# A change to a kernel

A Trainium2 kernel in Tile. Each change is traced through the code before it is run; then its result is given, and at the end why.

## The inputs

The reference program's inputs, by name, type and shape:

~~~text
x: float32 [4, 256, 256]
ctx_2048: float32 [4, 256, 256]
mask_BxS2_bk0: bool [4, 256]
L0_attn_Wq: float32 [256, 2048]
L0_attn_bq: float32 [2048]
L0_attn_Wk: float32 [256, 512]
L0_attn_bk: float32 [512]
L0_attn_Wv: float32 [256, 512]
L0_attn_bv: float32 [512]
L0_attn_Wo: float32 [2048, 256]
L0_attn_bo: float32 [256]
L0_ffn_c_fc: float32 [256, 1024]
L0_ffn_c_proj: float32 [256, 1024]
L1_attn_w_q: float32 [256, 256]
L1_attn_w_k: float32 [256, 256]
L1_attn_w_v: float32 [256, 256]
L1_attn_w_o: float32 [256, 256]
L1_xattn_wq: float32 [256, 256]
L1_xattn_bq: float32 [256]
L1_xattn_wkv: float32 [512, 256]
L1_xattn_bkv: float32 [512]
L1_xattn_wp: float32 [256, 256]
L1_xattn_bp: float32 [256]
L1_ffn_w1: float32 [1024, 256]
L1_ffn_b1: float32 [1024]
L1_ffn_w2: float32 [256, 1024]
L1_ffn_b2: float32 [256]
L2_attn_Wq: float32 [256, 256]
L2_attn_Wk: float32 [64, 256]
L2_attn_Wv: float32 [64, 256]
L2_attn_Wo: float32 [256, 256]
L2_ffn_router_w: float32 [8, 256]
L2_ffn_w1: float32 [8, 256, 64]
L2_ffn_w2: float32 [8, 64, 256]
L2_ffn_w3: float32 [8, 256, 64]
L3_attn_W_in: float32 [256, 1024]
L3_attn_conv_w: float32 [512, 1, 3]
L3_attn_conv_b: float32 [512]
L3_attn_W_x: float32 [512, 160]
L3_attn_W_dt: float32 [128, 512]
L3_attn_b_dt: float32 [512]
L3_attn_A_log: float32 [512, 16]
L3_attn_D: float32 [512]
L3_attn_W_out: float32 [512, 256]
L3_xattn_ln_w: float32 [256]
L3_xattn_ln_b: float32 [256]
L3_xattn_wq: float32 [2048, 256]
L3_xattn_wq_scale: float32 []
L3_xattn_q_in_scale: float32 [256]
L3_xattn_wqx: float32 [2048, 256]
L3_xattn_wqx_scale: float32 []
L3_xattn_qx_in_scale: float32 [256]
L3_xattn_wk: float32 [1024, 256]
L3_xattn_wk_scale: float32 []
L3_xattn_k_in_scale: float32 [256]
L3_xattn_wv: float32 [1024, 256]
L3_xattn_wv_scale: float32 []
L3_xattn_v_in_scale: float32 [256]
L3_xattn_w_kv_x: float32 [2048, 256]
L3_xattn_qln_w: float32 [128]
L3_xattn_qln_b: float32 [128]
L3_xattn_kln_w: float32 [128]
L3_xattn_kln_b: float32 [128]
L3_xattn_qxln_w: float32 [128]
L3_xattn_qxln_b: float32 [128]
L3_xattn_kxln_w: float32 [128]
L3_xattn_kxln_b: float32 [128]
L3_xattn_wproj: float32 [256, 4096]
L3_xattn_proj_w_scale: float32 []
L3_xattn_proj_in_scale: float32 []
L3_xattn_proj_smooth: float32 [4096]
L3_ffn_norm_w: float32 [256]
L3_ffn_router_w: float32 [32, 256]
L3_ffn_w1: float32 [32, 256, 256]
L3_ffn_w2: float32 [32, 128, 256]
L3_ffn_sg: float32 [256, 256]
L3_ffn_su: float32 [256, 256]
L3_ffn_sd: float32 [256, 256]
~~~

## The kernel

This version passes the check below. Parts that the changes do not touch are left out, as marked.

~~~python
import math
from contextlib import ExitStack
import numpy as np
import concourse.bass as bass
import concourse.tile as tile
from concourse import bass_isa, mybir
from concourse.masks import make_identity
from concourse._compat import with_exitstack
F32 = mybir.dt.float32
BF16 = mybir.dt.bfloat16
FP8 = mybir.dt.float8e4
I32 = mybir.dt.int32
U32 = mybir.dt.uint32
U8 = mybir.dt.uint8
AF = mybir.ActivationFunctionType
ALU = mybir.AluOpType
AX = mybir.AxisListType
P = 128
B = 4
S = 256
D = 256
NT = B * S // P
NEG = -1e30
ROUND = 12582912.0
class Kern:
    def __init__(self, tc, ctx, a):
        self.tc, self.nc, self.ctx, self.a = tc, tc.nc, ctx, a
        self.n = 0
        self.flip = 0
        pool = lambda name, **kw: ctx.enter_context(tc.tile_pool(name=name, **kw))
        self.cp = pool("const", bufs=1)
        self.wp = pool("weights", bufs=4)
        self.ps = pool("psum", bufs=1, space=bass.MemoryType.PSUM)
        self.work = None
    def t(self, shape, dtype=F32, tag=None, bufs=None, pool=None):
        self.n += 1
        name = f"{tag or 'c'}_{self.n}"
        kw = {} if bufs is None else {"bufs": bufs}
        return (pool or self.work).tile(list(shape), dtype, tag=tag or name, name=name, **kw)
    def const(self, shape, dtype=F32):
        return self.t(shape, dtype, pool=self.cp)
    def bank(self, tag="mm", dtype=F32):
        n = 512 if dtype == F32 else 1024
        return self.t([P, n], dtype, tag, {"mm": 4, "tr": 2, "acc": 2}[tag], self.ps)
    def wslot(self):
        return Slot(self.t([P, 4096], F32, "w", None, self.wp))
    def load(self, out, in_):
        self.nc.sync.dma_start(out, in_)
    def evict(self, out, in_):
        self.flip ^= 1
        if self.flip:
            self.nc.vector.tensor_copy(out, in_)
        else:
            self.nc.scalar.copy(out, in_)
    def evict_scale(self, out, in_, scale):
        self.flip ^= 1
        if self.flip:
            self.nc.vector.tensor_scalar_mul(out, in_, scale)
        else:
            self.nc.scalar.mul(out, in_, scale)
    def evict_affine(self, out, in_, scale, bias):
        self.flip ^= 1
        if self.flip:
            self.nc.vector.tensor_scalar(out, in_, scale, bias, ALU.mult, ALU.add)
        else:
            self.nc.scalar.activation(out, in_, AF.Identity, bias=bias, scale=scale)
    def rsqrt(self, x, eps, tag="rs"):
        nc, v = self.nc, self.nc.vector
# ... lines 69 to 76 left out
        for _ in range(3):
# ... lines 78 to 81 left out
    def stats(self, mv, x):
        n = x.shape[-1]
        k = -(-n // 512)
        st = self.t([P, k, 6], F32, "bnst", 4)
        for i in range(k):
            self.nc.vector.bn_stats(st[:, i, :], x[:, i * 512 : min(n, (i + 1) * 512)])
        self.nc.vector.bn_aggr(mv, st.rearrange("p k s -> p (k s)"))
    def layernorm(self):
        nc = self.nc
        for h in range(2):
            mv = self.t([P, 4, 2], F32, "lnmv", 2)
            for i in range(4):
                self.stats(mv[:, i, :], self.X[:, 4 * h + i, :])
            r = self.rsqrt(mv[:, :, 1], 1e-5, "ln")
            for i in range(4):
                t = 4 * h + i
                nc.vector.tensor_scalar(
                    self.XN[:, t, :], self.X[:, t, :], mv[:, i, 0:1], r[:, i : i + 1],
                    ALU.subtract, ALU.mult,
                )
    def to_features(self, out, src, evict=None):
        for h in range(2):
            for c in range(2):
                b = self.bank("tr")
                for i in range(4):
                    self.nc.tensor.transpose(
                        b[:, i * P : (i + 1) * P],
                        src[:, 4 * h + i, c * P : (c + 1) * P], self.identf,
                    )
                (evict or (lambda c, o, s: self.evict(o, s)))(
                    c, out[:, c, h * 512 : (h + 1) * 512], b
                )
    def transpose_bf(self, out, blocks):
        b = self.bank("tr", BF16)
        for i, s in enumerate(blocks):
            self.nc.tensor.transpose(b[:, i * P : (i + 1) * P], s, self.identb)
        self.evict(out, b[:, : len(blocks) * P])
    def add_rows(self, t, ps, scale=None):
        x = self.X[:, t, :]
        if scale is None:
            self.nc.vector.tensor_add(x, ps, x)
        else:
            self.nc.vector.scalar_tensor_tensor(x, ps, scale, x, ALU.mult, ALU.add)
    def add_bias(self, bc):
        for t in range(NT):
            self.nc.gpsimd.tensor_tensor(self.X[:, t, :], self.X[:, t, :], bc, ALU.add)
    def to_e4m3fn(self, q, v, tag="q8", bufs=2):
        ve = self.nc.vector
        n = v.shape[1]
        a8 = self.t([P, n], FP8, tag + "a", bufs)
        b8 = self.t([P, n], FP8, tag + "b", bufs)
        c = self.t([P, n], BF16, tag + "c", bufs)
        ve.tensor_scalar(a8, v, 240.0, -240.0, ALU.min, ALU.max, saturate=False)
        ve.tensor_scalar(b8, v, 0.5, None, ALU.mult, saturate=False)
        ve.tensor_scalar(c, b8, 120.0, -120.0, ALU.min, ALU.max)
        ve.tensor_tensor(c, b8, c, ALU.subtract)
        ve.scalar_tensor_tensor(q, c, 2.0, a8, ALU.mult, ALU.add)
# ... lines 139 to 143 left out
        sums = self.t([P, 1], F32, "tsum", 2)
# ... lines 145 to 155 left out
    def round_to(self, out, x, scale, tmp):
        v = self.nc.vector
        v.tensor_scalar(tmp, x, scale, ROUND, ALU.mult, ALU.add)
        v.tensor_scalar_sub(out, tmp, ROUND)
    def row_quant(self, x, num, eps, tag="rq"):
        v = self.nc.vector
        s = self.t([P, 2], F32, tag, 4)
        v.tensor_reduce(s[:, 0:1], x, AX.X, ALU.max, apply_absolute_value=True)
        v.tensor_scalar(s[:, 0:1], s[:, 0:1], 1.0 / num, eps / num, ALU.mult, ALU.max)
        v.reciprocal(s[:, 1:2], s[:, 0:1])
        return s[:, 0:1], s[:, 1:2]
    def setup(self):
        nc, a = self.nc, self.a
        self.X = self.const([P, NT, D])
        self.XN = self.const([P, NT, D])
        self.XNT = self.const([P, 2, B * S])
        self.C = self.const([P, NT, D])
        self.CT = self.const([P, 2, B * S])
        for h in range(2):
            s = slice(4 * h, 4 * h + 4)
            self.load(self.X[:, s, :], a["x"].rearrange("(t p) d -> p t d", p=P)[:, s, :])
        self.identf = self.const([P, P])
        make_identity(nc, self.identf)
        self.identb = self.const([P, P], BF16)
        nc.vector.tensor_copy(self.identb, self.identf)
        self.ones = self.const([P, P])
        nc.vector.memset(self.ones, 1.0)
        zero = self.const([P, P])
        nc.vector.memset(zero, 0.0)
        cm = self.const([P, P])
        nc.gpsimd.affine_select(
            cm, zero, pattern=[[-1, P]], compare_op=ALU.is_ge, fill=NEG, base=0,
            channel_multiplier=1,
        )
        self.causal = self.const([P, P], BF16)
        nc.vector.tensor_copy(self.causal, cm)
        self.sm = {}
        for name in SMALL:
            self.sm[name] = self.const(a[name].shape)
            nc.scalar.dma_start(self.sm[name], a[name])
    def load_ctx(self):
        self.load(self.C, self.a["ctx"].rearrange("(t p) d -> p t d", p=P))
    def exp_rows(self, sc, sums, widths=(S, S), scale=1.0):
        nc = self.nc
        mx = self.t([P, 2], F32, "smx", 4)
        pr = self.t([P, 2, S], F32, "prob", 3)
        if widths[0] == widths[1]:
            nc.vector.tensor_reduce(mx, sc, AX.X, ALU.max, negate=True)
        else:
            for t in range(2):
                nc.vector.tensor_reduce(
                    mx[:, t : t + 1], sc[:, t, : widths[t]], AX.X, ALU.max, negate=True
                )
        if scale != 1.0:
            nc.vector.tensor_scalar_mul(mx, mx, scale)
        for t in range(2):
            w = widths[t]
            nc.scalar.activation(
                pr[:, t, :w], sc[:, t, :w], AF.Exp, bias=mx[:, t : t + 1], scale=scale,
                accum_out=sums[:, t : t + 1],
            )
        return pr
    def probs_T(self, pr, ri):
        nc = self.nc
        dg = self.t([P, 2, P], F32, "diag", 3)
        for t in range(2):
            nc.gpsimd.tensor_scalar(dg[:, t, :], self.identf, ri[:, t : t + 1], 1.0, ALU.mult, ALU.mult)
        tb = self.bank("tr")
# ... lines 224 to 227 left out
        pt = self.t([P, 2, S], F32, "pt", 2)
        self.evict(pt.rearrange("p c s -> p (c s)"), tb)
        return pt
    def out_proj(self, t, o, w):
        nc = self.nc
        b = self.bank("tr")
        for c in range(2):
            nc.tensor.transpose(b[:, c * P : (c + 1) * P], o[:, c * P : (c + 1) * P], self.identf)
        oT = self.t([P, 2 * P], F32, "oT", 2)
        self.evict(oT, b[:, : 2 * P])
        ps = self.bank()
        for c in range(2):
            nc.tensor.matmul(ps[:, :D], oT[:, c * P : (c + 1) * P], w[:, c, :], start=c == 0, stop=c == 1)
        self.add_rows(t, ps[:, :D])
class Slot:
    def __init__(self, tile_):
        self.tile, self.at = tile_, 0
    def take(self, *shape, parts=P):
        n = math.prod(shape)
        v = self.tile[:parts, self.at : self.at + n]
        self.at += n
        assert self.at <= 4096
        if len(shape) == 2:
            v = v.rearrange("p (a b) -> p a b", a=shape[0])
        elif len(shape) == 3:
            v = v.rearrange("p (a b c) -> p a b c", a=shape[0], b=shape[1])
        return v
def rows(ap):
    return ap.rearrange("(c p) m -> p c m", p=P)
def l0_attn(k):
    nc, a = k.nc, k.a
    s0, s1, s2 = k.wslot(), k.wslot(), k.wslot()
    wk, wv = s0.take(2, 512), s0.take(2, 512)
    bv, bo = s0.take(512), s0.take(256)
    wq, wo = s1.take(2, 2048), s2.take(16, 256)
# ... lines 263 to 268 left out
    bq, bk = k.sm["L0_attn_bq"], k.sm["L0_attn_bk"]
# ... lines 270 to 274 left out
    for hf in range(2):
        tk = slice(hf * 512, hf * 512 + 512)
        kt = k.t([P, 4, 512], F32, "kt", 1)
        v = k.t([P, 4, 512], F32, "v", 1)
        ot = k.t([P, 16, 512], F32, "ot", 1)
# ... lines 280 to 290 left out
        for h in range(16):
            g = h // 4
            b = k.bank()
            for c in range(2):
                nc.tensor.matmul(b, wq[:, c, h * P : (h + 1) * P], k.XNT[:, c, tk], start=c == 0, stop=c == 1)
            qt = k.t([P, 512], F32, "qt", 2)
            nc.vector.tensor_scalar(qt, b, bq[:, h : h + 1], scale, ALU.add, ALU.mult)
            for j in range(2):
                attend(k, qt[:, j * S : (j + 1) * S], kt[:, g, j * S : (j + 1) * S],
                       v[:, 2 * j : 2 * j + 2, g * P : (g + 1) * P],
                       lambda o: k.evict(ot[:, h, j * S : (j + 1) * S], o))
        for t in range(4):
            b = k.bank("acc")
            for h in range(16):
                nc.tensor.matmul(b[:, :D], ot[:, h, t * P : (t + 1) * P], wo[:, h, :], start=h == 0, stop=h == 15)
            k.add_rows(4 * hf + t, b[:, :D])
def attend(k, qt, kt, v, done):
    nc = k.nc
    sc = k.bank().rearrange("p (t s) -> p t s", t=2)
    for t in range(2):
        nc.tensor.matmul(sc[:, t, :], qt[:, t * P : (t + 1) * P], kt, start=True, stop=True)
    sm = k.t([P, 2], F32, "ssum", 4)
    pr = k.exp_rows(sc, sm)
    ri = k.t([P, 2], F32, "sinv", 4)
    nc.vector.reciprocal(ri, sm)
    pt = k.probs_T(pr, ri)
    ob = k.bank("acc")
    for c in range(2):
        nc.tensor.matmul(ob[:, :S], v[:, c, :], pt[:, c, :], start=c == 0, stop=c == 1)
    done(ob[:, :S])
def attend_narrow(k, nh, dh, q, kk, v, causal):
    nc = k.nc
    sums = k.t([P, nh, 2], F32, "sums", 2)
    acc = [k.bank("acc") for _ in range(2)]
    blocks = [(0, 0), (0, 1), (1, 1)] if causal else [(0, 0), (0, 1), (1, 0), (1, 1)]
    for h in range(nh):
        sc = k.bank().rearrange("p (t s) -> p t s", t=2)
        qh, kh, vh = q(h), kk(h), v(h)
        widths = (P, S) if causal else (S, S)
        for t in range(2):
            nc.tensor.matmul(sc[:, t, : widths[t]], qh[:, t * P : (t + 1) * P], kh[:, : widths[t]],
                             start=True, stop=not causal)
            if causal:
                nc.tensor.matmul(sc[:, t, t * P : (t + 1) * P], k.identb, k.causal, start=False, stop=True)
        pr = k.exp_rows(sc, sums[:, h, :], widths)
        tb = k.bank("tr")
        for i, (c, t) in enumerate(blocks):
            nc.tensor.transpose(tb[:, i * P : (i + 1) * P], pr[:, t, c * P : (c + 1) * P], k.identf)
        pt = k.t([P, 512], F32, "pt", 3)
        w = len(blocks) * P
        k.evict(pt[:, :w], tb[:, :w])
        for t in range(2):
            use = [(i, c) for i, (c, tt) in enumerate(blocks) if tt == t]
            for n, (i, c) in enumerate(use):
                nc.tensor.matmul(acc[t][:, h * dh : (h + 1) * dh], pt[:, i * P : (i + 1) * P], vh[:, c, :],
                                 start=n == 0, stop=n == len(use) - 1)
    inv = k.t([P, nh, 2], F32, "sinv", 2)
    nc.vector.reciprocal(inv, sums)
    o = k.t([P, 2, nh * dh], F32, "o", 2)
    for t in range(2):
        nc.vector.tensor_tensor(
            o[:, t, :].rearrange("p (h d) -> p h d", d=dh),
            acc[t][:, : nh * dh].rearrange("p (h d) -> p h d", d=dh),
            inv[:, :, t : t + 1].to_broadcast([P, nh, dh]), ALU.mult,
        )
    return o
def l0_xattn(k):
    nc = k.nc
    k.layernorm()
    k.to_features(k.CT, k.C)
    nb = NT * 2
    xn = k.XN.rearrange("p t (c e) -> p (t c) e", e=P)
    cn = k.C.rearrange("p t (c e) -> p (t c) e", e=P)
    sx = k.t([P, nb], F32, "sx", 1)
    sw = k.t([P, nb], F32, "sw", 1)
    am = k.t([P, nb], F32, "am", 1)
    nc.vector.tensor_reduce(sx, xn, AX.X, ALU.max, apply_absolute_value=True)
    nc.vector.tensor_reduce(am, cn, AX.X, ALU.max, apply_absolute_value=True)
    nc.gpsimd.partition_all_reduce(sw, am, channels=P, reduce_op=bass_isa.ReduceOp.max)
    nc.vector.tensor_scalar(sx, sx, 1e-4, 1.0 / 448.0, ALU.max, ALU.mult)
    nc.vector.tensor_scalar(sw, sw, 1e-6, 1.0 / 448.0, ALU.max, ALU.mult)
    qs = []
    for src, s in ((cn, sw), (xn, sx)):
        inv = k.t([P, nb], F32, "inv", 2)
        nc.vector.reciprocal(inv, s)
        q = k.t([P, nb, P], BF16, "q", 2)
        for h in range(4):
            bl = slice(4 * h, 4 * h + 4)
            v = k.t([P, 4 * P], F32, "v", 2)
            nc.vector.tensor_tensor(
                v.rearrange("p (c e) -> p c e", e=P), src[:, bl, :],
                inv[:, bl].unsqueeze(2).to_broadcast([P, 4, P]), ALU.mult,
            )
            k.to_e4m3fn(q[:, bl, :].rearrange("p c e -> p (c e)"), v)
        qt = k.t([P, 2, B * S], BF16, "qt", 2)
        for c in range(2):
            k.transpose_bf(qt[:, c, :], [q[:, 2 * t + c, :] for t in range(NT)])
        qs.append(qt)
    wt, xt = qs
    for t in range(NT):
        b = t // 2
        ps = k.bank().rearrange("p (c n) -> p c n", c=2)
        for c in range(2):
            nc.tensor.matmul(ps[:, c, :], xt[:, c, t * P : (t + 1) * P], wt[:, c, b * S : (b + 1) * S],
                             start=True, stop=True)
        comb = k.t([P, 2, 2], F32, "comb", 2)
        for n in range(2):
            nc.vector.tensor_mul(comb[:, n, :], sx[:, 2 * t : 2 * t + 2],
                                 sw[:, 4 * b + 2 * n : 4 * b + 2 * n + 2])
        for n in range(2):
            for c in range(2):
                x = k.X[:, t, n * P : (n + 1) * P]
                nc.vector.scalar_tensor_tensor(x, ps[:, c, n * P : (n + 1) * P], comb[:, n, c : c + 1], x,
                                               ALU.mult, ALU.add)
def l0_ffn(k):
    nc, a = k.nc, k.a
    s = k.wslot()
    w1, w2 = s.take(2, 1024), s.take(8, 256)
# ... lines 409 to 417 left out
    for t in range(NT):
        h = k.t([P, 1024], F32, "h", 3)
        for n in range(2):
            ps = k.bank()
            for c in range(2):
                nc.tensor.matmul(ps, k.XNT[:, c, t * P : (t + 1) * P], q1[:, c, n * 512 : (n + 1) * 512],
                                 start=c == 0, stop=c == 1)
            nc.vector.tensor_scalar(h[:, n * 512 : (n + 1) * 512], ps, a1, 0.0, ALU.mult, ALU.max)
        nc.scalar.activation(h, h, AF.Square)
        sc, inv = k.row_quant(h, 255.0, 1e-5)
        q = k.t([P, 1024], BF16, "qh", 3)
        k.round_to(q, h, inv, h)
        qt = k.t([P, 1024], BF16, "qht", 3)
        k.transpose_bf(qt, [q[:, c * P : (c + 1) * P] for c in range(8)])
        o = k.t([P, 1], F32, "os", 3)
        nc.vector.tensor_mul(o, sc, a2)
        ps = k.bank("acc")
        for c in range(8):
            nc.tensor.matmul(ps[:, :D], qt[:, c * P : (c + 1) * P], q2[:, c, :], start=c == 0, stop=c == 7)
        k.add_rows(t, ps[:, :D], o)
def l1_attn(k):
    nc, a = k.nc, k.a
    s = k.wslot()
    wq, wk, wv, wo = s.take(2, 512), s.take(2, 512), s.take(2, 256), s.take(2, 256)
    for w, name in ((wq, "wq"), (wk, "wk"), (wv, "wv"), (wo, "wo")):
        k.load(w, rows(a["L1_attn_" + name]))
    k.layernorm()
    k.to_features(k.XNT, k.XN)
    for hf in range(2):
        tk = slice(hf * 512, hf * 512 + 512)
        qt = k.t([P, 4, 512], F32, "qt", 2)
        kt = k.t([P, 4, 512], F32, "kt", 2)
        v = k.t([P, 4, D], F32, "v", 2)
        for g in range(4):
            for w, o, sc in ((wq, qt, 0.25), (wk, kt, 1.0)):
                b = k.bank()
                for c in range(2):
                    nc.tensor.matmul(b, w[:, c, g * P : (g + 1) * P], k.XNT[:, c, tk], start=c == 0, stop=c == 1)
                k.evict_scale(o[:, g, :], b, sc)
        for t in range(4):
            b = k.bank()
            for c in range(2):
                nc.tensor.matmul(b[:, :D], k.XNT[:, c, hf * 512 + t * P : hf * 512 + (t + 1) * P], wv[:, c, :],
                                 start=c == 0, stop=c == 1)
            k.evict(v[:, t, :], b[:, :D])
        for j in range(2):
            o = attend_narrow(
                k, 16, 16, lambda h: head16(qt, h, j), lambda h: head16(kt, h, j),
                lambda h: v[:, 2 * j : 2 * j + 2, h * 16 : (h + 1) * 16], True,
            )
            for t in range(2):
                k.out_proj(4 * hf + 2 * j + t, o[:, t, :], wo)
def head16(x, h, j):
    r = 32 * (h % 4)
    return x[r : r + 16, h // 4, j * S : (j + 1) * S]
def l1_xattn(k):
    nc, a = k.nc, k.a
    s, s2 = k.wslot(), k.wslot()
    wq, wk, wv, wp = s.take(4, 256), s.take(2, 512), s.take(2, 256), s.take(2, 256)
    bv, bp = s2.take(256), s2.take(256)
    for w, name in ((wq, "wq"), (wk, "wk"), (wv, "wv"), (wp, "wp")):
        k.load(w, rows(a["L1_xattn_" + name]))
    k.load(bv, a["L1_xattn_bv"].partition_broadcast(P))
    k.load(bp, a["L1_xattn_bp"].partition_broadcast(P))
    bq, bk = k.sm["L1_xattn_bq"], k.sm["L1_xattn_bk"]
    def qdq(x, tag):
        o = k.t([P, D], F32, tag, 3)
        sc, inv = k.row_quant(x, 127.0, 1e-8 * 127.0)
        k.round_to(o, x, inv, o)
        nc.vector.tensor_scalar_mul(o, o, sc)
        return o
    def turned(out, x):
        b = k.bank("tr")
        for c in range(2):
            nc.tensor.transpose(b[:, c * P : (c + 1) * P], x[:, c * P : (c + 1) * P], k.identf)
        k.evict(out, b[:, : 2 * P].rearrange("p (c n) -> p c n", c=2))
    wqT = k.t([P, 2, 512], F32, "wqT", 1)
    for g in range(4):
        turned(wqT[:, :, g * P : (g + 1) * P], qdq(wq[:, g, :], "wdq"))
    wpT = k.t([P, 2, 256], F32, "wpT", 1)
    for g in range(2):
        turned(wpT[:, :, g * P : (g + 1) * P], qdq(wp[:, g, :], "wdq"))
    k.layernorm()
    for t in range(NT):
        turned(k.XNT[:, :, t * P : (t + 1) * P], qdq(k.XN[:, t, :], "xdq"))
    k.add_bias(bp)
    for hf in range(2):
        tk = slice(hf * 512, hf * 512 + 512)
        qt = k.t([P, 4, 512], F32, "qt", 1)
        kt = k.t([P, 4, 512], F32, "kt", 1)
        v = k.t([P, 4, D], F32, "v", 2)
        for g in range(4):
            for w, src, o, bias, sc in ((wqT, k.XNT, qt, bq, 0.25), (wk, k.CT, kt, bk, 1.0)):
                b = k.bank()
                for c in range(2):
                    nc.tensor.matmul(b, w[:, c, g * P : (g + 1) * P], src[:, c, tk], start=c == 0, stop=c == 1)
                nc.vector.tensor_scalar(o[:, g, :], b, bias[:, g : g + 1], sc, ALU.add, ALU.mult)
        for t in range(4):
            b = k.bank()
            for c in range(2):
                nc.tensor.matmul(b[:, :D], k.CT[:, c, hf * 512 + t * P : hf * 512 + (t + 1) * P], wv[:, c, :],
                                 start=c == 0, stop=c == 1)
            nc.vector.tensor_add(v[:, t, :], b[:, :D], bv)
        for j in range(2):
            o = attend_narrow(
                k, 16, 16, lambda h: head16(qt, h, j), lambda h: head16(kt, h, j),
                lambda h: v[:, 2 * j : 2 * j + 2, h * 16 : (h + 1) * 16], False,
            )
            for t in range(2):
                k.out_proj(4 * hf + 2 * j + t, qdq(o[:, t, :], "odq"), wpT)
def l1_ffn(k):
    nc, a = k.nc, k.a
    s, s2 = k.wslot(), k.wslot()
    w1, w2 = s.take(2, 1024), s.take(8, 256)
    b1, b2 = s2.take(1024), s2.take(256)
    k.load(w1, rows(a["L1_ffn_w1T"]))
    k.load(w2, rows(a["L1_ffn_w2T"]))
    k.load(b1, a["L1_ffn_b1"].partition_broadcast(P))
    k.load(b2, a["L1_ffn_b2"].partition_broadcast(P))
    q1 = k.t([P, 2, 1024], BF16, "q1", 1)
    q2 = k.t([P, 8, 256], BF16, "q2", 1)
    flat = lambda w: w.rearrange("p c m -> p (c m)")
    a1 = k.ternary(flat(q1), flat(w1), 1e-8)
    a2 = k.ternary(flat(q2), flat(w2), 1e-8)
    k.layernorm()
    k.add_bias(b2)
    def quant(x, n, tag):
        mv = k.t([P, 2], F32, "qmv", 4)
        k.stats(mv, x)
        r = k.rsqrt(mv[:, 1:2], 1e-5, "q")
        y = k.t([P, n], F32, tag + "y", 2)
        nc.vector.tensor_scalar(y, x, mv[:, 0:1], r, ALU.subtract, ALU.mult)
        sc, inv = k.row_quant(y, 127.0, 1e-5)
        q = k.t([P, n], BF16, tag + "q", 2)
        k.round_to(q, y, inv, y)
        qt = k.t([P, n], BF16, tag + "t", 2)
        k.transpose_bf(qt, [q[:, c * P : (c + 1) * P] for c in range(n // P)])
        return qt, sc
    for t in range(NT):
        qt, sc = quant(k.XN[:, t, :], D, "a")
        o = k.t([P, 2], F32, "os", 3)
        nc.vector.tensor_mul(o[:, 0:1], sc, a1)
        h = k.t([P, 1024], F32, "h", 2)
        for n in range(2):
            ns = slice(n * 512, (n + 1) * 512)
            ps = k.bank()
            for c in range(2):
                nc.tensor.matmul(ps, qt[:, c * P : (c + 1) * P], q1[:, c, ns], start=c == 0, stop=c == 1)
            nc.vector.scalar_tensor_tensor(h[:, ns], ps, o[:, 0:1], b1[:, ns], ALU.mult, ALU.add)
        nc.scalar.activation(h, h, AF.Gelu)
        qt, sc = quant(h, 1024, "b")
        nc.vector.tensor_mul(o[:, 1:2], sc, a2)
        ps = k.bank("acc")
        for c in range(8):
            nc.tensor.matmul(ps[:, :D], qt[:, c * P : (c + 1) * P], q2[:, c, :], start=c == 0, stop=c == 7)
        k.add_rows(t, ps[:, :D], o[:, 1:2])
def l2_attn(k):
    nc, a = k.nc, k.a
    s = k.wslot()
    wq, wk, wv, wo = s.take(2, 1024), s.take(2, 256), s.take(2, 64), s.take(2, 256)
    for w, name in ((wq, "wq"), (wk, "wk"), (wv, "wv"), (wo, "wo")):
        k.load(w, rows(a["L2_attn_" + name]))
    k.layernorm()
    k.to_features(k.XNT, k.XN)
    for hf in range(2):
        tk = slice(hf * 512, hf * 512 + 512)
        qt = k.t([P, 8, 512], F32, "qt", 1)
        kt = k.t([P, 2, 512], F32, "kt", 2)
        v = k.t([P, 4, 64], F32, "v", 2)
        for w, o, n, sc in ((wq, qt, 8, 1.0 / math.sqrt(8.0)), (wk, kt, 2, 1.0)):
            for i in range(n):
                b = k.bank()
                for c in range(2):
                    nc.tensor.matmul(b, w[:, c, i * P : (i + 1) * P], k.XNT[:, c, tk], start=c == 0, stop=c == 1)
                k.evict_scale(o[:, i, :], b, sc)
        for t in range(4):
            b = k.bank()
            for c in range(2):
                nc.tensor.matmul(b[:, :64], k.XNT[:, c, hf * 512 + t * P : hf * 512 + (t + 1) * P], wv[:, c, :],
                                 start=c == 0, stop=c == 1)
            k.evict(v[:, t, :], b[:, :64])
        for j in range(2):
            js = slice(j * S, (j + 1) * S)
            def q(h):
                g = h // 4
                r = 32 * (g % 4)
                return qt[r : r + 8, (g // 4) * 4 + h % 4, js]
            def kk(h):
                g = h // 4
                r = 32 * (g % 4)
                return kt[r : r + 8, g // 4, js]
            vv = lambda h: v[:, 2 * j : 2 * j + 2, (h // 4) * 8 : (h // 4 + 1) * 8]
            o = attend_narrow(k, 32, 8, q, kk, vv, True)
            for t in range(2):
                k.out_proj(4 * hf + 2 * j + t, o[:, t, :], wo)
def l2_xattn(k):
    nc, a = k.nc, k.a
    mrow = k.t([1, B * S // 4], I32, "mrow", 1)
    k.load(mrow, a["mask"].rearrange("(o n) -> o n", o=1))
    mall = k.t([P, B * S // 4], I32, "mall", 1)
    k.load(mall, a["mask"].partition_broadcast(P))
    bias = k.t([1, B * S], F32, "bias", 1)
    nc.vector.tensor_scalar(bias, mrow.bitcast(U8), -NEG, NEG, ALU.mult, ALU.add)
    valid = k.t([P, B], F32, "valid", 1)
    nc.vector.tensor_reduce(valid, mall.bitcast(U8).rearrange("p (b s) -> p b s", b=B), AX.X, ALU.max)
    k.layernorm()
    k.to_features(k.XNT, k.XN)
    for b in range(B):
        bs = slice(b * S, (b + 1) * S)
        sc = k.bank().rearrange("p (t s) -> p t s", t=2)
        for t in range(2):
            ts_ = slice(b * S + t * P, b * S + (t + 1) * P)
            for c in range(2):
                nc.tensor.matmul(sc[:, t, :], k.XNT[:, c, ts_], k.CT[:, c, bs], start=c == 0, stop=False)
            nc.tensor.matmul(sc[:, t, :], k.ones[0:1, :], bias[:, bs], start=False, stop=True)
        sm = k.t([P, 2], F32, "ssum", 2)
        pr = k.exp_rows(sc, sm, scale=1.0 / 16.0)
        ri = k.t([P, 2], F32, "sinv", 2)
        nc.vector.reciprocal(ri, sm)
        nc.vector.tensor_scalar_mul(ri, ri, valid[:, b : b + 1])
        pt = k.probs_T(pr, ri)
        for t in range(2):
            o = k.bank("acc")
            for c in range(2):
                nc.tensor.matmul(o[:, :D], pt[:, c, t * P : (t + 1) * P], k.C[:, 2 * b + c, :],
                                 start=c == 0, stop=c == 1)
            k.add_rows(2 * b + t, o[:, :D])
# ... lines 645 to 661 left out
    nc.gpsimd.iota(it, pattern=[[1, n]], base=0, channel_multiplier=0)
# ... lines 663 to 673 left out
def router(k, w, n):
    nc = k.nc
    b = k.bank()
    for t in range(NT):
        for c in range(2):
            nc.tensor.matmul(b[:, t * n : (t + 1) * n], k.XNT[:, c, t * P : (t + 1) * P], w[:, c, :],
                             start=c == 0, stop=c == 1)
    lg = k.t([P, NT, n], F32, "logits", 1)
    k.evict(lg, b[:, : NT * n].rearrange("p (t n) -> p t n", n=n))
    return lg
# ... lines 684 to 686 left out
    w1, w3, w2, rw = s.take(2, 512), s.take(2, 512), s.take(4, 256), s.take(2, 8)
# ... lines 688 to 696 left out
    w1, w3, w2 = cast
# ... lines 698 to 703 left out
    for hf in range(2):
        tk = slice(hf * 512, hf * 512 + 512)
# ... lines 706 to 765 left out
        ps = k.bank()
# ... lines 767 to 770 left out
        ps = k.bank()
# ... lines 772 to 787 left out
        nc.scalar.activation(flat(e), flat(e), AF.Exp, scale=-1.0)
# ... lines 789 to 826 left out
def l3_xattn(k):
# ... lines 828 to 840 left out
        sc = sm[n + "_in_scale"]
        inv = k.t([P, 2], F32, "isc", 2)
# ... lines 843 to 862 left out
    for hg in range(4):
        sa, sb = k.wslot(), k.wslot()
        wq, wqx, wk, wv = sa.take(2, 512), sa.take(2, 512), sa.take(2, 256), sa.take(2, 256)
# ... lines 866 to 875 left out
        for b in range(B):
# ... lines 877 to 879 left out
            for t in range(2):
                ts_ = slice(b * S + t * P, b * S + (t + 1) * P)
                def product(ps, src, w):
                    for c in range(2):
                        nc.tensor.matmul(ps, src[:, c, ts_], w[:, c, :], start=c == 0, stop=c == 1)
# ... lines 885 to 932 left out
            for t in range(2):
# ... lines 934 to 937 left out
                k.add_rows(2 * b + t, ps[:, :D], psc)
def fp8_of(k, out, x, inv, scale):
    v = k.nc.vector
    n = x.shape[1]
# ... lines 942 to 948 left out
    k.to_e4m3fn(q, y, bufs=1)
    k.nc.scalar.mul(out, q, scale)
def l3_ffn(k):
# ... lines 952 to 957 left out
    nw = k.sm["L3_ffn_norm_w"]
# ... lines 959 to 970 left out
    def hidden(act, wg, wu):
        for hf in range(2):
            tk = slice(hf * 512, hf * 512 + 512)
            pg, pu = k.bank(), k.bank()
            for ps, w in ((pg, wg), (pu, wu)):
                for c in range(2):
                    nc.tensor.matmul(ps, w[:, c, :], k.XNT[:, c, tk], start=c == 0, stop=c == 1)
            sl = k.t([P, 512], F32, "silu", 3)
            nc.scalar.activation(sl, pg, AF.Silu)
            v.tensor_mul(act[:, tk], pu, sl)
# ... lines 981 to 984 left out
    for t in range(NT):
        ps = k.bank("acc")
        for c in range(2):
            nc.tensor.matmul(ps[:, :D], act[c][:, t * P : (t + 1) * P], sd[:, c, :], start=c == 0, stop=c == 1)
        k.add_rows(t, ps[:, :D])
    for q in range(8):
        s = k.wslot()
        w1 = s.take(4, 2, 256)
        w2 = s.take(4, 256)
        es = slice(4 * q, 4 * q + 4)
        k.load(w1, a["L3_ffn_w1"][es].rearrange("e (c p) m -> p e c m", p=P))
        k.load(w2, a["L3_ffn_w2"][es].rearrange("e p m -> p e m"))
        for i in range(4):
            e = 4 * q + i
            act = k.t([P, B * S], F32, "act", 3)
            hidden(act, w1[:, i, :, :P], w1[:, i, :, P:])
            for t in range(NT):
                ps = k.bank("acc")
                nc.tensor.matmul(ps[:, :D], act[:, t * P : (t + 1) * P], w2[:, i, :], start=True, stop=True)
                k.add_rows(t, ps[:, :D], g[:, t, e : e + 1])
BLOCKS = [
    l0_attn, l0_xattn, l0_ffn, l1_attn, l1_xattn, l1_ffn,
    l2_attn, l2_xattn, l2_ffn, l3_attn, l3_xattn, l3_ffn,
]
@with_exitstack
def decoder(ctx: ExitStack, tc: tile.TileContext, a, out, blocks=None):
    k = Kern(tc, ctx, a)
    k.setup()
    for f in BLOCKS if blocks is None else blocks:
        with tc.tile_pool(name=f.__name__, bufs=1) as work:
            k.work = work
            f(k)
    for h in range(2):
        s = slice(4 * h, 4 * h + 4)
        k.load(out.rearrange("(t p) d -> p t d", p=P)[:, s, :], k.X[:, s, :])
def _columns(v, n):
    return v.reshape(-1, n).T
def _spread(w, groups, heads, dh, stride=32):
    w = w.reshape(w.shape[0], groups, heads, dh)
    o = np.zeros((w.shape[0], groups, P // stride, stride), w.dtype)
    o[:, :, :heads, :dh] = w
    return o.reshape(w.shape[0], groups * P)
SMALL = [
    "L0_attn_bq", "L0_attn_bk", "L1_xattn_bq", "L1_xattn_bk",
# ... lines 1029 to 1059 left out
    wq = i["L2_attn_Wq"].T.reshape(D, 2, 4, 4, 8).transpose(0, 1, 3, 2, 4)
# ... lines 1061 to 1088 left out
def build(arrays, blocks=None):
    import concourse.bacc as bacc
    nc = bacc.Bacc("TRN2", target_bir_lowering=False, num_devices=1)
    aps = {}
    for name, v in arrays.items():
        aps[name] = nc.dram_tensor(
            f"in_{name}_dram", v.shape, mybir.dt.from_np(v.dtype), kind="ExternalInput"
        ).ap()
    out = nc.dram_tensor("out_0_dram", (B * S, D), F32, kind="ExternalOutput").ap()
    with tile.TileContext(nc) as tc:
        decoder(tc, aps, out, blocks)
    return nc
def kernel(**inputs):
    from concourse.bass_utils import run_bass_kernel_spmd
    arrays = {n: np.ascontiguousarray(v) for n, v in layout({n: np.asarray(v) for n, v in inputs.items()}).items()}
    nc = build(arrays)
    r = run_bass_kernel_spmd(nc, [{f"in_{n}_dram": v for n, v in arrays.items()}], core_ids=[0])
    return r.results[0]["out_0_dram"].reshape(B, S, D)
~~~

## The check

Each version is built for the chip and then run in the instruction-level simulator with its race detector on. The run must end, and the outputs must be finite and agree with the reference within bounds. A version can fail by a data race, a semaphore race, a deadlock, NaN or inf, wrong values, a read of memory that it has not written, or a refusal by the build. The simulator fills memory that was never written with NaN and refuses most reads of bytes that still belong to an earlier tile. Tile gives a tile its slot at its first write; tiles of one tag take their slots in the order in which the code first writes them, while other ready work may be reordered; a deadlock over slots is found when the kernel is built.

## Change 1, to the kernel above

~~~diff
--- before.py
+++ after.py
@@ -30,7 +30,7 @@
         pool = lambda name, **kw: ctx.enter_context(tc.tile_pool(name=name, **kw))
         self.cp = pool("const", bufs=1)
         self.wp = pool("weights", bufs=4)
-        self.ps = pool("psum", bufs=1, space=bass.MemoryType.PSUM)
+        self.ps = None
         self.work = None
     def t(self, shape, dtype=F32, tag=None, bufs=None, pool=None):
         self.n += 1
@@ -41,7 +41,12 @@
         return self.t(shape, dtype, pool=self.cp)
     def bank(self, tag="mm", dtype=F32):
         n = 512 if dtype == F32 else 1024
+        if self.paired and tag != "acc":
+            return self.pair(dtype)[:, 0, :]
         return self.t([P, n], dtype, tag, {"mm": 4, "tr": 2, "acc": 2}[tag], self.ps)
+    def pair(self, dtype=F32):
+        n = 512 if dtype == F32 else 1024
+        return self.t([P, 2, n], dtype, "pair", 3, self.ps)
     def wslot(self):
         return Slot(self.t([P, 4096], F32, "w", None, self.wp))
     def load(self, out, in_):
@@ -318,42 +323,137 @@
     for c in range(2):
         nc.tensor.matmul(ob[:, :S], v[:, c, :], pt[:, c, :], start=c == 0, stop=c == 1)
     done(ob[:, :S])
-def attend_narrow(k, nh, dh, q, kk, v, causal):
-    nc = k.nc
-    sums = k.t([P, nh, 2], F32, "sums", 2)
-    acc = [k.bank("acc") for _ in range(2)]
-    blocks = [(0, 0), (0, 1), (1, 1)] if causal else [(0, 0), (0, 1), (1, 0), (1, 1)]
-    for h in range(nh):
-        sc = k.bank().rearrange("p (t s) -> p t s", t=2)
-        qh, kh, vh = q(h), kk(h), v(h)
-        widths = (P, S) if causal else (S, S)
+class Narrow:
+    def __init__(self, k, n4, dh, share, causal, heads):
+        self.k, self.n4, self.dh, self.share, self.causal, self.heads = k, n4, dh, share, causal, heads
+        nc = k.nc
+        self.one = k.t([P, 1], F32, "onec", 1)
+        nc.vector.tensor_reduce(
+            self.one, k.identf.rearrange("p (j r) -> p j r", r=32)[:, :, dh], AX.X, ALU.add
+        )
+        self.mt = []
+        for n in range(2):
+            m = k.t([P, 2, n4, P], F32, f"mt{n}", 1)
+            nc.gpsimd.memset(m, 0.0)
+            self.mt.append(m)
+        nkv = 4 * n4 // share
+        self.v = []
+        for n in range(2):
+            v = k.t([P, 4, nkv, 32], F32, f"vp{n}", 1)
+            nc.gpsimd.memset(v, 0.0)
+            nc.gpsimd.memset(v[:, :, :, dh : dh + 1], 1.0)
+            self.v.append(v)
+    def maxima(self, n, qt, kt):
+        k, nc = self.k, self.k.nc
+        mt = self.mt[n % 2]
+        for i in range(self.n4):
+            pr = [k.pair().rearrange("p h (t s) -> p h t s", t=2) for _ in range(2)]
+            if self.causal:
+                for j in range(4):
+                    o = pr[j // 2][:, j % 2, :, :].rearrange("p t s -> p (t s)")
+                    for t in range(2):
+                        nc.tensor.matmul(o[:, 384 * t : 384 * t + P], k.identb, k.causal,
+                                         start=t == 0, stop=False, skip_group_check=True)
+            for t in range(2):
+                w = P if self.causal and t == 0 else S
+                for j in range(4):
+                    r = slice(32 * j, 32 * j + self.dh)
+                    nc.tensor.matmul(pr[j // 2][:, j % 2, t, :w], qt[r, i, t * P : (t + 1) * P],
+                                     kt[r, i // self.share, :w], start=t == 0 and not self.causal, stop=t == 1,
+                                     skip_group_check=True)
+            for p in range(2):
+                for t in range(2):
+                    w = P if self.causal and t == 0 else S
+                    c = mt[:, t, i, :].rearrange("p (j r) -> p j r", r=32)[:, 2 * p : 2 * p + 2, self.dh]
+                    nc.vector.tensor_reduce(c, pr[p][:, :, t, :w], AX.X, ALU.max, negate=True)
+            yield
+    def queries(self, n, qt):
+        k, nc = self.k, self.k.nc
+        mt = self.mt[n % 2]
+        qa = k.t([P, self.n4, S], F32, "qa", 2)
+        for g in range(self.n4 // 4):
+            b = k.pair().rearrange("p b (i s) -> p (b i) s", i=2)
+            for i in range(4):
+                for t in range(2):
+                    nc.tensor.transpose(b[:, i, t * P : (t + 1) * P], mt[:, t, 4 * g + i, :], k.identf)
+            for h in range(2):
+                s = slice(4 * g + 2 * h, 4 * g + 2 * h + 2)
+                nc.vector.tensor_tensor(qa[:, s, :], b[:, 2 * h : 2 * h + 2, :], qt[:, s, :], ALU.add)
+        return qa
+    def outputs(self, qa, kt, v, ot):
+        k, nc = self.k, self.k.nc
+        dh = self.dh
+        for i in range(self.n4):
+            st = [k.pair() for _ in range(2)]
+            g = i // self.share
+            w1 = P if self.causal else S
+            for c in range(2):
+                w = S if c == 0 else w1
+                for j in range(4):
+                    r = slice(32 * j, 32 * j + dh + 1)
+                    nc.tensor.matmul(st[j // 2][:, j % 2, c * S : c * S + w], kt[r, g, c * P : (c + 1) * P],
+                                     qa[r, i, S - w :], start=c == 0, stop=c == 1, skip_group_check=True)
+            pt = []
+            for p in range(2):
+                o = k.t([P, 2, S + w1], F32, "pt", 4 if self.causal else 3)
+                nc.scalar.activation(o, st[p][:, :, : S + w1], AF.Exp)
+                if self.causal:
+                    for b in range(2):
+                        z = o[:, :, b * S : b * S + P]
+                        nc.gpsimd.affine_select(z, z, pattern=[[0, 2], [1, P]], compare_op=ALU.is_ge, fill=0.0,
+                                                base=0, channel_multiplier=-1)
+                pt.append(o)
+            if i % 2 == 0:
+                acc = k.bank("acc").rearrange("p (i s) -> p i s", i=2)
+            for c in range(2):
+                w = S if c == 0 else w1
+                for j in range(4):
+                    hd = 4 * g + j
+                    nc.tensor.matmul(acc[32 * j : 32 * j + 32, i % 2, S - w :], v[:, c, hd, :],
+                                     pt[j // 2][:, j % 2, c * S : c * S + w], start=c == 0, stop=c == 1,
+                                     skip_group_check=True)
+            if i % 2:
+                k.evict(ot[:, i - 1 : i + 1, :], acc)
+            yield
+    def rows(self, ot):
+        k, nc = self.k, self.k.nc
+        dh, n4 = self.dh, self.n4
+        o = k.t([P, 2, 4 * n4 * dh], F32, "o", 2)
         for t in range(2):
-            nc.tensor.matmul(sc[:, t, : widths[t]], qh[:, t * P : (t + 1) * P], kh[:, : widths[t]],
-                             start=True, stop=not causal)
-            if causal:
-                nc.tensor.matmul(sc[:, t, t * P : (t + 1) * P], k.identb, k.causal, start=False, stop=True)
-        pr = k.exp_rows(sc, sums[:, h, :], widths)
-        tb = k.bank("tr")
-        for i, (c, t) in enumerate(blocks):
-            nc.tensor.transpose(tb[:, i * P : (i + 1) * P], pr[:, t, c * P : (c + 1) * P], k.identf)
-        pt = k.t([P, 512], F32, "pt", 3)
-        w = len(blocks) * P
-        k.evict(pt[:, :w], tb[:, :w])
-        for t in range(2):
-            use = [(i, c) for i, (c, tt) in enumerate(blocks) if tt == t]
-            for n, (i, c) in enumerate(use):
-                nc.tensor.matmul(acc[t][:, h * dh : (h + 1) * dh], pt[:, i * P : (i + 1) * P], vh[:, c, :],
-                                 start=n == 0, stop=n == len(use) - 1)
-    inv = k.t([P, nh, 2], F32, "sinv", 2)
-    nc.vector.reciprocal(inv, sums)
-    o = k.t([P, 2, nh * dh], F32, "o", 2)
-    for t in range(2):
-        nc.vector.tensor_tensor(
-            o[:, t, :].rearrange("p (h d) -> p h d", d=dh),
-            acc[t][:, : nh * dh].rearrange("p (h d) -> p h d", d=dh),
-            inv[:, :, t : t + 1].to_broadcast([P, nh, dh]), ALU.mult,
-        )
-    return o
+            for g in range(n4 // 4):
+                b = k.bank("tr")
+                for i in range(4):
+                    nc.tensor.transpose(b[:, i * P : (i + 1) * P], ot[:, 4 * g + i, t * P : (t + 1) * P], k.identf)
+                b = b.rearrange("p (i j r) -> p i j r", i=4, j=4)
+                inv = k.t([P, 4, 4], F32, "sinv", 4)
+                nc.vector.reciprocal(inv, b[:, :, :, dh])
+                nc.vector.tensor_tensor(
+                    self.heads(o[:, t, :], g), b[:, :, :, :dh],
+                    inv.unsqueeze(3).to_broadcast([P, 4, 4, dh]), ALU.mult,
+                )
+        return o
+    def run(self, batches, project, done):
+        k = self.k
+        last = None
+        for n in batches + [None]:
+            new = None if n is None else project(n)
+            a = iter(()) if n is None else self.maxima(n, *new[:2])
+            if last is None:
+                b = iter(())
+            else:
+                m, (qt, kt, v) = last
+                ot = k.t([P, self.n4, S], F32, "ot", 2)
+                b = self.outputs(self.queries(m, qt), kt, v, ot)
+            for _ in range(self.n4):
+                next(a, None)
+                next(b, None)
+            for _ in a:
+                pass
+            for _ in b:
+                pass
+            if last is not None:
+                done(m, self.rows(ot))
+            last = None if n is None else (n, new)
 def l0_xattn(k):
     nc = k.nc
     k.layernorm()
@@ -443,33 +543,38 @@
         k.load(w, rows(a["L1_attn_" + name]))
     k.layernorm()
     k.to_features(k.XNT, k.XN)
-    for hf in range(2):
-        tk = slice(hf * 512, hf * 512 + 512)
-        qt = k.t([P, 4, 512], F32, "qt", 2)
-        kt = k.t([P, 4, 512], F32, "kt", 2)
-        v = k.t([P, 4, D], F32, "v", 2)
-        for g in range(4):
-            for w, o, sc in ((wq, qt, 0.25), (wk, kt, 1.0)):
+    nw = Narrow(k, 4, 16, 1, True, lambda o, g: o.rearrange("p (i j d) -> p i j d", i=4, j=4))
+    half = {}
+    def project(n):
+        hf, j = n // 2, n % 2
+        if j == 0:
+            tk = slice(hf * 512, hf * 512 + 512)
+            qt = k.t([P, 4, 512], F32, "qt", 2)
+            kt = k.t([P, 4, 512], F32, "kt", 2)
+            v = nw.v[hf]
+            for g in range(4):
                 b = k.bank()
                 for c in range(2):
-                    nc.tensor.matmul(b, w[:, c, g * P : (g + 1) * P], k.XNT[:, c, tk], start=c == 0, stop=c == 1)
-                k.evict_scale(o[:, g, :], b, sc)
-        for t in range(4):
-            b = k.bank()
-            for c in range(2):
-                nc.tensor.matmul(b[:, :D], k.XNT[:, c, hf * 512 + t * P : hf * 512 + (t + 1) * P], wv[:, c, :],
-                                 start=c == 0, stop=c == 1)
-            k.evict(v[:, t, :], b[:, :D])
-        for j in range(2):
-            o = attend_narrow(
-                k, 16, 16, lambda h: head16(qt, h, j), lambda h: head16(kt, h, j),
-                lambda h: v[:, 2 * j : 2 * j + 2, h * 16 : (h + 1) * 16], True,
-            )
-            for t in range(2):
-                k.out_proj(4 * hf + 2 * j + t, o[:, t, :], wo)
-def head16(x, h, j):
-    r = 32 * (h % 4)
-    return x[r : r + 16, h // 4, j * S : (j + 1) * S]
+                    nc.tensor.matmul(b, wq[:, c, g * P : (g + 1) * P], k.XNT[:, c, tk], start=c == 0, stop=c == 1)
+                k.evict_scale(qt[:, g, :], b, 0.25)
+                b = k.bank()
+                for c in range(2):
+                    nc.tensor.matmul(b, wk[:, c, g * P : (g + 1) * P], k.XNT[:, c, tk], start=c == 0, stop=c == 1)
+                k.evict_affine(kt[:, g, :], b, 1.0, nw.one)
+            for t in range(4):
+                b = k.bank()
+                for c in range(2):
+                    nc.tensor.matmul(b[:, :D], k.XNT[:, c, hf * 512 + t * P : hf * 512 + (t + 1) * P], wv[:, c, :],
+                                     start=c == 0, stop=c == 1)
+                k.evict(v[:, t, :, :16], b[:, :D].rearrange("p (h d) -> p h d", d=16))
+            half[hf] = qt, kt, v
+        qt, kt, v = half[hf]
+        js = slice(j * S, (j + 1) * S)
+        return qt[:, :, js], kt[:, :, js], v[:, 2 * j : 2 * j + 2]
+    def done(n, o):
+        for t in range(2):
+            k.out_proj(2 * n + t, o[:, t, :], wo)
+    nw.run(list(range(B)), project, done)
 def l1_xattn(k):
     nc, a = k.nc, k.a
     s, s2 = k.wslot(), k.wslot()
@@ -499,32 +604,40 @@
         turned(wpT[:, :, g * P : (g + 1) * P], qdq(wp[:, g, :], "wdq"))
     k.layernorm()
     for t in range(NT):
-        turned(k.XNT[:, :, t * P : (t + 1) * P], qdq(k.XN[:, t, :], "xdq"))
+        turned(k.XNT[:, :, t * P : (t + 1) * P], qdq(k.XN[:, t, :], "wdq"))
     k.add_bias(bp)
-    for hf in range(2):
-        tk = slice(hf * 512, hf * 512 + 512)
-        qt = k.t([P, 4, 512], F32, "qt", 1)
-        kt = k.t([P, 4, 512], F32, "kt", 1)
-        v = k.t([P, 4, D], F32, "v", 2)
-        for g in range(4):
-            for w, src, o, bias, sc in ((wqT, k.XNT, qt, bq, 0.25), (wk, k.CT, kt, bk, 1.0)):
+    nw = Narrow(k, 4, 16, 1, False, lambda o, g: o.rearrange("p (i j d) -> p i j d", i=4, j=4))
+    bk1 = k.t([P, 4], F32, "bk1", 1)
+    nc.vector.tensor_scalar_add(bk1, bk, nw.one)
+    half = {}
+    def project(n):
+        hf, j = n // 2, n % 2
+        if j == 0:
+            tk = slice(hf * 512, hf * 512 + 512)
+            qt = k.t([P, 4, 512], F32, "qt", 2)
+            kt = k.t([P, 4, 512], F32, "kt", 2)
+            v = nw.v[hf]
+            for g in range(4):
+                for w, src, o, bias, sc in ((wqT, k.XNT, qt, bq, 0.25), (wk, k.CT, kt, bk1, 1.0)):
+                    b = k.bank()
+                    for c in range(2):
+                        nc.tensor.matmul(b, w[:, c, g * P : (g + 1) * P], src[:, c, tk], start=c == 0, stop=c == 1)
+                    nc.vector.tensor_scalar(o[:, g, :], b, bias[:, g : g + 1], sc, ALU.add, ALU.mult)
+            for t in range(4):
                 b = k.bank()
                 for c in range(2):
-                    nc.tensor.matmul(b, w[:, c, g * P : (g + 1) * P], src[:, c, tk], start=c == 0, stop=c == 1)
-                nc.vector.tensor_scalar(o[:, g, :], b, bias[:, g : g + 1], sc, ALU.add, ALU.mult)
-        for t in range(4):
-            b = k.bank()
-            for c in range(2):
-                nc.tensor.matmul(b[:, :D], k.CT[:, c, hf * 512 + t * P : hf * 512 + (t + 1) * P], wv[:, c, :],
-                                 start=c == 0, stop=c == 1)
-            nc.vector.tensor_add(v[:, t, :], b[:, :D], bv)
-        for j in range(2):
-            o = attend_narrow(
-                k, 16, 16, lambda h: head16(qt, h, j), lambda h: head16(kt, h, j),
-                lambda h: v[:, 2 * j : 2 * j + 2, h * 16 : (h + 1) * 16], False,
-            )
-            for t in range(2):
-                k.out_proj(4 * hf + 2 * j + t, qdq(o[:, t, :], "odq"), wpT)
+                    nc.tensor.matmul(b[:, :D], k.CT[:, c, hf * 512 + t * P : hf * 512 + (t + 1) * P], wv[:, c, :],
+                                     start=c == 0, stop=c == 1)
+                per = lambda x: x.rearrange("p (h d) -> p h d", d=16)
+                nc.vector.tensor_add(v[:, t, :, :16], per(b[:, :D]), per(bv))
+            half[hf] = qt, kt, v
+        qt, kt, v = half[hf]
+        js = slice(j * S, (j + 1) * S)
+        return qt[:, :, js], kt[:, :, js], v[:, 2 * j : 2 * j + 2]
+    def done(n, o):
+        for t in range(2):
+            k.out_proj(2 * n + t, qdq(o[:, t, :], "wdq"), wpT)
+    nw.run(list(range(B)), project, done)
 def l1_ffn(k):
     nc, a = k.nc, k.a
     s, s2 = k.wslot(), k.wslot()
@@ -579,37 +692,39 @@
         k.load(w, rows(a["L2_attn_" + name]))
     k.layernorm()
     k.to_features(k.XNT, k.XN)
-    for hf in range(2):
-        tk = slice(hf * 512, hf * 512 + 512)
-        qt = k.t([P, 8, 512], F32, "qt", 1)
-        kt = k.t([P, 2, 512], F32, "kt", 2)
-        v = k.t([P, 4, 64], F32, "v", 2)
-        for w, o, n, sc in ((wq, qt, 8, 1.0 / math.sqrt(8.0)), (wk, kt, 2, 1.0)):
-            for i in range(n):
+    nw = Narrow(k, 8, 8, 4, True, lambda o, g: o.rearrange("p (g j i d) -> p g i j d", g=2, j=4, i=4)[:, g])
+    half = {}
+    def project(n):
+        hf, j = n // 2, n % 2
+        if j == 0:
+            tk = slice(hf * 512, hf * 512 + 512)
+            qt = k.t([P, 8, 512], F32, "qt", 2)
+            kt = k.t([P, 2, 512], F32, "kt", 2)
+            v = nw.v[hf]
+            for i in range(8):
                 b = k.bank()
                 for c in range(2):
-                    nc.tensor.matmul(b, w[:, c, i * P : (i + 1) * P], k.XNT[:, c, tk], start=c == 0, stop=c == 1)
-                k.evict_scale(o[:, i, :], b, sc)
-        for t in range(4):
-            b = k.bank()
-            for c in range(2):
-                nc.tensor.matmul(b[:, :64], k.XNT[:, c, hf * 512 + t * P : hf * 512 + (t + 1) * P], wv[:, c, :],
-                                 start=c == 0, stop=c == 1)
-            k.evict(v[:, t, :], b[:, :64])
-        for j in range(2):
-            js = slice(j * S, (j + 1) * S)
-            def q(h):
-                g = h // 4
-                r = 32 * (g % 4)
-                return qt[r : r + 8, (g // 4) * 4 + h % 4, js]
-            def kk(h):
-                g = h // 4
-                r = 32 * (g % 4)
-                return kt[r : r + 8, g // 4, js]
-            vv = lambda h: v[:, 2 * j : 2 * j + 2, (h // 4) * 8 : (h // 4 + 1) * 8]
-            o = attend_narrow(k, 32, 8, q, kk, vv, True)
-            for t in range(2):
-                k.out_proj(4 * hf + 2 * j + t, o[:, t, :], wo)
+                    nc.tensor.matmul(b, wq[:, c, i * P : (i + 1) * P], k.XNT[:, c, tk], start=c == 0, stop=c == 1)
+                k.evict_scale(qt[:, i, :], b, 1.0 / math.sqrt(8.0))
+            for i in range(2):
+                b = k.bank()
+                for c in range(2):
+                    nc.tensor.matmul(b, wk[:, c, i * P : (i + 1) * P], k.XNT[:, c, tk], start=c == 0, stop=c == 1)
+                k.evict_affine(kt[:, i, :], b, 1.0, nw.one)
+            for t in range(4):
+                b = k.bank()
+                for c in range(2):
+                    nc.tensor.matmul(b[:, :64], k.XNT[:, c, hf * 512 + t * P : hf * 512 + (t + 1) * P], wv[:, c, :],
+                                     start=c == 0, stop=c == 1)
+                k.evict(v[:, t, :, :8], b[:, :64].rearrange("p (h d) -> p h d", d=8))
+            half[hf] = qt, kt, v
+        qt, kt, v = half[hf]
+        js = slice(j * S, (j + 1) * S)
+        return qt[:, :, js], kt[:, :, js], v[:, 2 * j : 2 * j + 2]
+    def done(n, o):
+        for t in range(2):
+            k.out_proj(2 * n + t, o[:, t, :], wo)
+    nw.run(list(range(B)), project, done)
 def l2_xattn(k):
     nc, a = k.nc, k.a
     mrow = k.t([1, B * S // 4], I32, "mrow", 1)
@@ -1006,13 +1121,16 @@
     l0_attn, l0_xattn, l0_ffn, l1_attn, l1_xattn, l1_ffn,
     l2_attn, l2_xattn, l2_ffn, l3_attn, l3_xattn, l3_ffn,
 ]
+PAIRED = (l1_attn, l1_xattn, l2_attn)
 @with_exitstack
 def decoder(ctx: ExitStack, tc: tile.TileContext, a, out, blocks=None):
     k = Kern(tc, ctx, a)
     k.setup()
     for f in BLOCKS if blocks is None else blocks:
-        with tc.tile_pool(name=f.__name__, bufs=1) as work:
-            k.work = work
+        with tc.tile_pool(name=f.__name__, bufs=1) as work, tc.tile_pool(
+            name=f.__name__ + "_psum", bufs=1, space=bass.MemoryType.PSUM
+        ) as ps:
+            k.work, k.ps, k.paired = work, ps, f in PAIRED
             f(k)
     for h in range(2):
         s = slice(4 * h, 4 * h + 4)
~~~

### Trace

1. The hunks, in order.
 - `__init__`: `self.ps` becomes `None`; `weights` stays at `bufs=4`.
 - `bank`/`pair`: new PSUM tag "pair", [P, 2, 512] F32, 3 slots; under `paired`, "mm" and "tr" route to it.
 - `attend_narrow` is replaced by class `Narrow`: SBUF tags onec, mt0/mt1, vp0/vp1, qa, pt, ot, o, sinv.
 - `l1_attn`, `l1_xattn`, `l2_attn`: `project`/`done` closures; tags qt and kt at 2 slots; `bk1`; "xdq" and "odq" merged into "wdq".
 - `decoder`: one PSUM pool per block; sets `k.ps` and `k.paired`.

2. PSUM space. A paired block has 3 × 4 KiB + 2 × 2 KiB = 16 KiB, which is 8 banks. An unpaired block has 4 + 2 + 2 = 8 banks. A BF16 pair is 2 × 1024 × 2 B = 4 KiB as well. `k.work, k.ps, k.paired = work, ps, f in PAIRED` runs before `f(k)`, and the printed `setup` calls no `bank`. This closes.

3. `maxima`, causal, i = 0. Does one row tile collide with another in a bank? Output `pr[j // 2][:, j % 2, t, :w]` gives j = 0, 1, 2, 3 four separate banks, so each 32-row tile has its own. Flags: the mask goes to columns 0:128 with start, then to 384:512 without. At t = 0 the scores add onto 0:128. At t = 1 they cover 256:512: bits are clear on 256:384 (overwrite) and set on 384:512 (add). The Trainium skill's PSUM page gives exactly this accumulate-or-overwrite rule. Non-causal: start at t = 0 clears the bank, and t = 1 overwrites clear columns. Values are right.

4. The reduce writes `mt[:, t, i, 32j + dh]` as [P, 2] from [P, 2, w]. The rest of mt is the memset zero. `self.mt[n % 2]` alternates, and `queries(m)` reads the other parity from the one that `maxima(m + 1)` writes. `queries` is evaluated as an argument, before either generator advances. This closes.

5. The extra row. `one` sums `identf[p, 32j + dh]` over j, giving 1 at partitions 32j + dh. `evict_affine(kt, b, 1.0, nw.one)` adds it to K. The transposes put the negated maxima in row 32j + dh, and the add with qt makes qa: one PSUM and one SBUF input, legal for VectorE. The printed `_spread` zeros padding rows; the calls in `layout`, including the padding of bq and bk, are left out.

6. `outputs`, causal. c = 0 has w = 256, columns 0:256, queries 0:256; c = 1 has w = 128, columns 256:384, queries 128:256. Exp reads 0:384, all written. `affine_select` keeps q − key ≥ 0 on 0:128 and 256:384, the two diagonal blocks. It is on SBUF, so GpSimd may do it. Row slices have 17 or 9 rows from 32j, inside one row tile.

7. Does the start of odd i destroy the even i sum? `acc[32*j : 32*j + 32, i % 2, S - w :]` uses quadrant j. For even i, c = 0 starts and c = 1 adds, so it is finished before odd i clears bits, and only bits are cleared. All 128 partitions and 512 columns are written before `k.evict(ot[:, i - 1 : i + 1, :], acc)`. This is sound.

8. Head order. L1: `hd = 4 * g + j`, output view (i j d), so head 4i + j. L2: share 4, kv head 4(i // 4) + j, output view (g j i d), head 16g + 4j + i. The removed `q(h)` used r = 32((h // 4) % 4) and index 4(h // 16) + h % 4, the same map. The denominator is column dh, where `vp` holds 1.0.

9. Slots of "pair": is there a cycle? At a middle trip, `maxima` i writes two pairs and its reduces release them; `outputs` i then writes two, and its exps release them. Each third tile waits only on readers of earlier tiles. For pt, two tiles are live in 3 or 4 slots. For qt, two halves have 2 slots. acc is one tile over two trips, with 2 slots. No cycle appears.

10. SBUF space, `l1_xattn`, in bytes per partition. Work pool:
 - wdq 3 × 1024 = 3072; wqT 4096; wpT 2048
 - mt0 and mt1, 2 × 4096 = 8192; vp0 and vp1, 2 × 8192 = 16384
 - qt 16384; kt 16384; pt 3 × 4096 = 12288
 - qa 8192; ot 8192; o 4096; oT 2048

 Sum 101376. Weights: 4 × 16384 = 65536. Constants: X, XN, XNT, C, CT at 8192 each = 40960, plus identf, ones, zero, cm at 512 and identb, causal at 256 = 2560. Total 210432, against about 208 KiB. That leaves about 2,400 for SMALL and the small tags. SMALL's full list is not visible, so this one cannot be settled.

11. SBUF space, `l2_attn`, with n4 = 8 and dh = 8:
 - qt [P, 8, 512] F32 = 16384, now 2 slots: 32768 (the old line had 1)
 - kt 2 × 4096 = 8192
 - mt0 and mt1 [P, 2, 8, 128], 2 × 8192 = 16384
 - vp0 and vp1 [P, 4, 8, 32], 2 × 4096 = 8192
 - pt [P, 2, 384], 4 × 3072 = 12288
 - qa [P, 8, 256], 2 × 8192 = 16384
 - ot the same, 16384
 - o 2 × 2048 = 4096; oT 2 × 1024 = 2048

 Sum 116736. With 65536 + 40960 + 2560 the total is 225792, or 220.5 KiB, before SMALL, lnmv, bnst, rsqrt scratch and sinv.

12. Can any of that be absent while `l2_attn` is open? `self.cp` and `self.wp` are entered on the decoder's exit stack, so they last the whole kernel. `wslot` uses one tag "w" with the pool's 4 buffers of 16 KiB. Tags in `work` are distinct, so none shares another's slots. The Trainium skill's SBUF page gives 224 KiB active per partition on trn2 and about 208 KiB usable after the 16 KiB DMA scratch. 225792 less about 212,800 is about 13,000 bytes too many. Only if no scratch were reserved (229376) could it fit.

13. Did the old `l2_attn` fit? Its printed tags: qt 16384, kt 8192, v 2048, prob 3 × 2048, pt 3 × 2048, o 4096, oT 2048, about 45056. With 109056 that is about 154112, far below the limit. The limit therefore agrees with the passing code, and the overflow comes from the second qt slot, mt, qa and ot.

14. Forecast. The arithmetic, flags, bank use and slot order of the new attention trace clean. The space of `l2_attn` exceeds the usable partition by at least 12.5 KiB on every schedule, and allocation precedes any run. The expected outcome is a refusal by the build for lack of SBUF space; the remaining doubt is whether the full 16 KiB is held back.

Verdict before the run: the build refuses it (chance of passing: 10 in 100).

### Result

The version was refused by the build.

~~~text
ValueError: Not enough space for pool "l2_attn" with 114.65625 kb per partition, max_allocated=0 in MemoryType.SB. There was 100 kb per partition left
  Pool allocated at kernel.py:1130
  line 1222, in kernel: nc = build(arrays)
  line 1217, in build: decoder(tc, aps, out, blocks)
~~~

## Trying a fix

Step 11 found this: its 116736 bytes are 114 KiB, the small tags bring pool "l2_attn" to the message's 114.65625, and 100 were left. A repair must free 14.65625 KiB. Single "qa" and "ot" slots free 16; a single "qt" slot would not survive project(2) preceding queries(1).

~~~diff
--- before.py
+++ after.py
@@ -371,5 +371,5 @@
         k, nc = self.k, self.k.nc
         mt = self.mt[n % 2]
-        qa = k.t([P, self.n4, S], F32, "qa", 2)
+        qa = k.t([P, self.n4, S], F32, "qa", 1)
         for g in range(self.n4 // 4):
             b = k.pair().rearrange("p b (i s) -> p (b i) s", i=2)
@@ -443,5 +443,5 @@
             else:
                 m, (qt, kt, v) = last
-                ot = k.t([P, self.n4, S], F32, "ot", 2)
+                ot = k.t([P, self.n4, S], F32, "ot", 1)
                 b = self.outputs(self.queries(m, qt), kt, v, ot)
             for _ in range(self.n4):
~~~

The pool falls to 98.65625 KiB against 100. The loops drain outputs(m) before queries(m + 1) writes "qa", and rows(m) reads "ot" before the next outputs writes it, so each single slot waits only on earlier code and forms no cycle. Both L1 blocks shrink by 8 KiB. What remains is a numeric or race fault in the new attention that the allocation error hid; steps 3 to 9 make that unlikely. Chance of passing: 85 in 100.

The patched version passed the check.

The pass confirms that the smaller pool fits and that single `qa` and `ot` slots form no cycle; the patched version was not run on a chip. For the check the patch cures the fault, since the space is no longer asked for. It gives up part of the change's overlap: the next batch's `qa` waits for the last reads of the old one. Another place is `qt`, projected per batch in two half-size slots. That, and the remark on a single `qt` slot, were not run.

## Why change 1 failed

The rule is the message's: a pool must fit what the pools still open leave. `self.cp` and `self.wp` stay open for the whole kernel, the second with 4 × 16 KiB. Before the change, the block's printed large tags needed 44 KiB, which protected it.

On a chip. The build refuses this version, so no program exists and nothing reaches a chip.

The trace in hindsight. Steps 11 and 12 decided it, and both hold when recounted.

The refusal settles the doubt of steps 12 and 14: space without the scratch reserve did not save the block. Step 10's doubt over `l1_xattn` closes too: the build names the later `l2_attn`, and the patched version, where `qa` and `ot` take 8 KiB less in `l1_xattn`, passed. Step 5 rested on left-out `layout` lines for bq and bk. The attention of steps 3 to 9 ran first in the patched version, whose outputs agreed with the reference and whose build found no cycle of slots.

To carry over. When a rewrite of a block adds SBUF tiles or slots, or enlarges them, sum every tag times its slots for the largest instance (here `n4` = 8 in `l2_attn`) and add the pools that stay open, constants and weights, before looking at anything finer.
